# A change to a kernel

A Trainium2 kernel in raw Bass. Each change is traced through the code before it is run; then its result is given, and at the end why.

## The inputs

From the reference program:

~~~python
kernel_name = 'mk_flamingo_gated_d1_seqx_r4_1dc17b'
~~~

The reference program's inputs, by name, type and shape:

~~~text
x: float32 [4, 1024, 256]
ctx_1024: float32 [4, 77, 256]
g_xattn: float32 [1]
g_ffn: float32 [1]
L0_xattn_Wq: float32 [256, 256]
L0_xattn_bq: float32 [256]
L0_xattn_Wk: float32 [256, 256]
L0_xattn_bk: float32 [256]
L0_xattn_Wv: float32 [256, 256]
L0_xattn_bv: float32 [256]
L0_xattn_Wo: float32 [256, 256]
L0_xattn_bo: float32 [256]
L0_ffn_w_router: float32 [256, 8]
L0_ffn_w1: float32 [8, 256, 1024]
L0_ffn_b1: float32 [8, 1024]
L0_ffn_w2: float32 [8, 1024, 256]
L0_ffn_b2: float32 [8, 256]
~~~

## The kernel

This version passes the check below. Parts that the changes do not touch are left out, as marked.

~~~python
from contextlib import ExitStack
import concourse.bass as bass
from concourse import mybir
F32 = mybir.dt.float32
F16 = mybir.dt.float16
BF16 = mybir.dt.bfloat16
I32 = mybir.dt.int32
U32 = mybir.dt.uint32
ALU = mybir.AluOpType
ACT = mybir.ActivationFunctionType
AX = mybir.AxisListType
P = 128
BATCH, SEQ, D = 4, 1024, 256
KEYS = 77
HEADS = 16
DH = D // HEADS
E = 8
HID = 1024
TOKENS = BATCH * SEQ
LN_EPS = 1e-5
KC = D // P
HC = HID // P
PAIR = 2 * P
PAIRS = TOKENS // PAIR
PAIRS_PER_BATCH = SEQ // PAIR
TILES = TOKENS // P
BAND = 2 * DH
BANDS = P // BAND
SCORES = HEADS * KEYS
QUAD = 4 * KEYS
PCH = -(-SCORES // P)
VW = DH + 1
# ... lines 33 to 41 stand in the diff
MAX_TILES = TOKENS * 2 // SLOTS + E - 1
EARLY_TILES = 4
EARLY_PAIRS = 10
LATE_TILES = MAX_TILES - EARLY_TILES
assert EARLY_PAIRS * 4 * 128 > (EARLY_TILES - 1) * SLOTS + E * (SLOTS - 1)
FULL_TILES = MAX_TILES - 2 * (E - 1)
RUNS = 2 * E
REGION = TOKENS + SLOTS
# ... lines 50 to 80 stand in the diff
        return
    eng.wait_ge(sem, value)
def settled(eng, sem, item, per=1, part=None):
    ready(eng, sem, item, per, part)
    eng.nop(nofuse=True)
# ... lines 86 to 92 stand in the diff
    return 0 <= i < TILES
def pipeline(even, odd, first=-2):
    for j in range(first, PAIRS):
        even(j)
        odd(j)
def setup_phase(nc, t, k):
    banks = k.banks
    with ExitStack() as ctx:
        def sb(name, shape, dt=F32):
# ... lines 102 to 108 stand in the diff
        ctx_t = sb("ctx_t", [P, KC, BATCH * KEYS])
        key_hi, key_lo = (sb(n, [P, KC, BATCH * KEYS], F16) for n in ("key_hi", "key_lo"))
        bias_rows = sb("bias_rows", [E * HC + 3 * KC, P])
        head_mask = sb("head_mask", [P, P // DH], F16)
        odd_head = sb("odd_head", [P, 2])
        iota_i = sb("iota_i", [P, E], I32)
# ... lines 115 to 154 stand in the diff
                              t["L0_ffn_b1"].rearrange("e (m p) -> (e m) p", p=P)).then_inc(ld_bias, 16)
                for i, b in enumerate(("bq", "bk")):
                    act.dma_start(bias_rows[n_bias + KC * i:n_bias + KC * (i + 1), :].rearrange(
                        "c (r q) -> c r q", q=BAND),
                        t["L0_xattn_" + b].rearrange("(r c q) -> c r q", c=KC, q=BAND)).then_inc(ld_bias, 16)
# ... lines 160 to 162 left out
                for c in range(KC):
                    act.activation(ctx_t[:, c], banks[:, c, 0:BATCH * KEYS], ACT.Copy).then_inc(ctx_sb, 1)
                act.wait_ge(bias_done, 1)
                act.activation(k.bias_t[:], banks[:, 2, 0:n_bias + 3 * KC], ACT.Copy).then_inc(bias_sb, 1)
                act.wait_ge(bias_sb, 1)
                for c in range(KC):
# ... lines 169 to 183 stand in the diff
                pool.memset(k.ones[:], 1.0).then_inc(made, 1)
                pool.memset(head_mask[:], 1.0).then_inc(made, 1)
                pool.wait_ge(made, 3)
                pool.affine_select(out=k.ident[:], in_=k.ident[:], compare_op=ALU.not_equal, fill=1.0, base=0,
                                   pattern=[[-1, P]], channel_multiplier=1).then_inc(made, 1)
                pool.affine_select(out=k.before[:], in_=k.ones[:], compare_op=ALU.is_gt, fill=0.0, base=0,
                                   pattern=[[1, P]], channel_multiplier=-1).then_inc(made, 1)
                pool.affine_select(out=head_mask[:], in_=head_mask[:], compare_op=ALU.is_ge, fill=0.0, base=0,
                                   pattern=[[-DH, P // DH]], channel_multiplier=1).then_inc(made, 1)
# ... lines 193 to 196 left out
                pool.wait_ge(made, 6)
                pool.affine_select(out=head_mask[:], in_=head_mask[:], compare_op=ALU.is_ge, fill=0.0, base=DH - 1,
                                   pattern=[[DH, P // DH]], channel_multiplier=-1).then_inc(made, 1)
                pool.iota(iota_i[:], pattern=[[1, E]], base=0, channel_multiplier=0).then_inc(made, 1)
                pool.iota(iota_j[:], pattern=[[1, MAX_TILES + 1]], base=0, channel_multiplier=0).then_inc(made, 1)
                pool.iota(k.token_no[:], pattern=[[P, TOKENS // P]], base=0, channel_multiplier=1).then_inc(made, 1)
                pool.memset(k.minus_half[:], -0.5).then_inc(made, 1)
                pool.memset(k.seen[:], 0.0).then_inc(made, 1)
                pool.memset(k.pad_rows[:], 0.0).then_inc(made, 1)
                pool.wait_ge(made, 13)
                pool.iota(k.pad_rows[:, :, ROW - 1:ROW].bitcast(I32), pattern=[[P, SB], [1, 1]], base=TOKENS,
                          channel_multiplier=1).then_inc(made, 1)
                pool.wait_ge(made, 14)
                pool.tensor_copy(k.ident_bf[:], k.ident[:]).then_inc(made, 1)
# ... lines 211 to 223 stand in the diff
                pool.wait_ge(top_made, 2)
                pool.affine_select(out=k.spread_top[0:HEADS], in_=k.spread_top[0:HEADS], compare_op=ALU.is_ge, fill=0.0,
                                   base=0, pattern=[[1, PCH * P]], channel_multiplier=-KEYS).then_inc(top_made, 1)
                pool.wait_ge(top_made, 3)
                pool.affine_select(out=k.spread_top[0:HEADS], in_=k.spread_top[0:HEADS], compare_op=ALU.is_ge, fill=0.0,
                                   base=KEYS - 1, pattern=[[-1, PCH * P]], channel_multiplier=KEYS).then_inc(top_made, 1)
# ... lines 230 to 299 stand in the diff
                pe.wait_ge(ld_ctx, 16)
                for c in range(KC):
                    for b in range(BATCH):
# ... lines 303 to 352 stand in the diff
def tile_exists(tile):
    return not isinstance(tile, int) or 0 <= tile < MAX_TILES
def tile_pipeline(eng, step, first):
    for s in range(first, LOOP_TILES.start):
# ... lines 357 to 361 left out
        step(s // 2, s % 2)
def main_phase(nc, t, k, out, routed):
    S, T, V = k.banks[:, 0:4], k.banks[:, 4:7], k.banks[:, 7]
# ... lines 365 to 371 stand in the diff
    H = k.banks[:, 4:8]
    X_T = NORM
    Y = [PROJ, TURN]
    x_rows = t["x"].rearrange("b s d -> (b s) d").rearrange("(j t p) d -> j p t d", t=2, p=P)
    out_rows = out[0:TOKENS, :].rearrange("(j t p) d -> j p t d", t=2, p=P)
    with ExitStack() as ctx:
        def sb(name, shape, dt=F32):
            return ctx.enter_context(nc.sbuf_tensor(name, shape, dt))
        def sem(name):
            return ctx.enter_context(nc.semaphore(name))
        x_in, prob, row, pos, scat, x_in_ld = k.x_in, k.prob, k.row, k.pos, k.scat, k.x_in_ld
        q_hi, q_lo, x_norm, xn_t = k.q_hi, k.q_lo, k.x_norm, k.xn_t
        stats, mv, var_eps, rstd, neg_mean = k.stats, k.mv, k.var_eps, k.rstd, k.neg_mean
        top, top_t = k.top, k.top_t
        x_res = sb("x_res", [P, 2, 2, D])
        attn_t = sb("attn_t", [P, KC, PAIR])
# ... lines 388 to 394 stand in the diff
        best = sb("best", [P, 2, E])
        best_i = sb("best_i", [P, 2, E], U32)
        l_shift = sb("l_shift", [P, 2, E])
# ... lines 398 to 429 left out
        y = prob_t[:].rearrange("p c n -> p (c n)")[:, 0:2 * SB * D].rearrange("p (i b d) -> p i b d", i=2, b=SB)
        b2_b = k.arena[:, 0:E * D].rearrange("p (e d) -> p e d", e=E)
        meta = sb("meta", [P, 2, SB, E + 1])
        place = sb("place", [P, 2, E])
# ... lines 434 to 440 stand in the diff
            sem(n) for n in ("score_ps", "top_ps", "x2t_ps", "pt_ps", "av_ps", "logit_ps", "ot_ps", "wo_ps", "rank_ps"))
        top_t_sb, x2t_sb, pt_sb, prob_abs, ot_sb, router_exp, w_hi, norm2 = (
            sem(n) for n in ("top_t_sb", "x2t_sb", "pt_sb", "prob_abs", "ot_sb", "router_exp", "w_hi", "norm2"))
        top_sb, den_sb, attn_sb, x2_sb, stats2, router, places = (
            sem(n) for n in ("top_sb", "den_sb", "attn_sb", "x2_sb", "stats2", "router", "places"))
        factors2, res_bo, row_sb, w_lo = (sem(n) for n in ("factors2", "res_bo", "row_sb", "w_lo"))
        ROUTER_OPS = 12
        PLACE_OPS = 5
        count_ps, plan_consts, plan, early_plan = (sem(n) for n in ("count_ps", "plan_consts", "plan", "early_plan"))
        PLAN_OPS = 21
        EARLY_OPS = 15
        b2_ld = sem("b2_ld")
        x_row, row_ld = k.x_row, k.row_ld
        added = [sem(f"added{i}") for i in range(2)]
        xt_done, x_hi_sb, x_lo_sb = sem("xt_done"), sem("x_hi_sb"), sem("x_lo_sb")
        hid_ps, hid_sb, h_hi_sb, h_lo_sb = (sem(n) for n in ("hid_ps", "hid_sb", "h_hi_sb", "h_lo_sb"))
        y_ps, y_bias, y_sb, meta_sb = (sem(n) for n in ("y_ps", "y_bias", "y_sb", "meta_sb"))
        def expert(eng, tile):
            if isinstance(tile, int) and tile < EARLY_TILES:
                eng.wait_ge(early_plan, EARLY_OPS)
            elif isinstance(tile, int) and tile == EARLY_TILES:
                eng.wait_ge(plan, PLAN_OPS)
# ... lines 463 to 465 left out
        with nc.Block() as block:
            @block.sync
            def _(sp):
                def even(j):
# ... lines 470 to 488 stand in the diff
                        ready(sp, x2_st[(j - 1) % 2], (j - 1) // 2 - 1, 16)
                        sp.dma_start(x_res[:, (j - 1) % 2], x_rows[j - 1]).then_inc(x_res_ld[(j - 1) % 2], 16)
                def load_tile(j, pj):
                    ready(sp, xt_done, j - 2)
                    ready(sp, meta_sb, j - 2)
                    load_rows(sp, k, routed, j, pj)
                def step(m, par):
                    j, mj, pj = item(m, par, 2)
                    if isinstance(j, int) and j == FULL_TILES_LOADED:
                        sp.wait_ge(k.pads, 16 * (E + 1))
                    if tile_exists(j):
                        load_tile(j, pj)
                    if isinstance(j, int) and j == EARLY_TILES:
                        for e in range(E):
# ... lines 503 to 509 stand in the diff
                for i in range(ROWS_HELD):
                    sp.wait_ge(scat[i], 64 * len(range(i, EARLY_PAIRS, ROWS_HELD)))
                load_rows(sp, k, routed, 0, 0)
                even(PAIRS)
                odd(PAIRS)
                sp.wait_ge(score_ps, 4 * TILES)
# ... lines 516 to 520 left out
                sp.wait_ge(wo_ps, PAIRS)
# ... lines 522 to 610 left out
                    pool.wait_ge(added[i], 16 * SB * ((MAX_TILES + 1 - i) // 2))
            @block.scalar
            def _(act):
# ... lines 614 to 623 stand in the diff
                    act.activation(top_t[:], MAX_T, ACT.Copy).then_inc(top_t_sb, 1)
                def exponentials(i):
                    ready(act, av_ps, i - 1)
                    for g, (first, n) in enumerate(CHUNK_GROUPS):
                        ready(act, pt_ps, i, 3, g + 1)
                        act.activation(prob_t[:, first:first + n, :].rearrange("p c n -> p (c n)"), T[:, g, 0:n * P],
                                       ACT.Exp, scale=DH ** -0.5).then_inc(pt_sb, 1)
                def copy_normalised(j):
                    ready(act, xt_ps, j)
                    ready(act, q_ps, j - 1)
                    act.activation(xn_t[:].rearrange("p c n -> p (c n)"), NORM, ACT.Copy).then_inc(xt_sb, 1)
# ... lines 635 to 668 left out
                def high_rows(j):
# ... lines 670 to 672 left out
                    act.activation(x_hi.rearrange("p c n -> p (c n)"), X_T, ACT.Copy).then_inc(x_hi_sb, 1)
# ... lines 674 to 682 left out
                def even(j):
                    i = 2 * j
# ... lines 685 to 691 stand in the diff
                        copy_top(i - 1)
                    if follows(j + 1):
                        ready(act, q_ps, j + 1)
                        ready(act, score_ps, i - 1, 4)
                        for c in range(KC):
                            act.activation(q_hi[:, (j + 1) % 2, c], PROJ[:, c * PAIR:(c + 1) * PAIR], ACT.Identity,
                                           bias=k.bias_t[:, n_bias + c:n_bias + c + 1]).then_inc(q_sb, 1)
# ... lines 699 to 702 left out
                    if token_tile(i - 1):
                        exponentials(i - 1)
                def odd(j):
# ... lines 706 to 714 stand in the diff
                    if exists(j):
                        high_half(j, 1)
                    if exists(j + 2):
                        copy_normalised(j + 2)
# ... lines 719 to 1075 left out
            def _(pe):
# ... lines 1077 to 1092 left out
                def scores(i):
# ... lines 1094 to 1096 left out
                    for c in range(KC):
                        for n, (rows, keys) in enumerate(((q_hi, k.keys_hi), (q_hi, k.keys_lo), (q_lo, k.keys_hi))):
                            for r in range(BANDS):
                                band = slice(r * BAND, (r + 1) * BAND)
                                mm = pe.matmul(S[:, r, c * 2 * KEYS:(c + 1) * 2 * KEYS],
                                               rows[band, j % 2, c, tile * P:(tile + 1) * P],
                                               keys[band, b, c].rearrange("p a n -> p (a n)"),
# ... lines 1104 to 1115 stand in the diff
                            ready(pe, prob_abs, i)
                        for c in range(n):
                            pe.matmul(T[:, g, c * P:(c + 1) * P], prob[:, i % 2, (first + c) * P:(first + c + 1) * P],
                                      k.ident[:], is_transpose=True, start=(c == 0), stop=False, skip_group_check=True)
                        if g == 0:
                            ready(pe, top_t_sb, i)
                        for c in range(n):
                            mm = pe.matmul(T[:, g, c * P:(c + 1) * P], k.spread_top[:, (first + c) * P:(first + c + 1) * P],
                                           top_t[:], start=False, stop=(c == n - 1), skip_group_check=True)
                        mm.then_inc(pt_ps, 1)
# ... lines 1126 to 1132 stand in the diff
                        for c in range(start, start + size):
                            first, n = chunk_heads(c)
                            mm = pe.matmul(V[:, first * VW:(first + n) * VW], prob_t[:, c, :], k.v_rows[:, b, c, 0:n * VW],
                                           start=(c == 0), stop=(c == PCH - 1), skip_group_check=True)
                    mm.then_inc(av_ps, 1)
                def turn_pair(dst, src, done):
                    for c in range(KC):
                        for tile in range(2):
                            mm = pe.transpose(dst[:, c * PAIR + tile * P:c * PAIR + (tile + 1) * P],
                                              src[:, tile, c * P:(c + 1) * P], k.ident[:])
                    mm.then_inc(done, 1)
                def turn_normalised(j):
                    ready(pe, norm1, j, 2)
                    ready(pe, xt_sb, j - 1)
                    turn_pair(NORM, x_norm, xt_ps)
# ... lines 1148 to 1159 left out
                def turn_rows(j):
                    ready(pe, norm2, j, 2)
                    ready(pe, ot_sb, min(j + 1, PAIRS - 1), KC)
                    turn_pair(TURN, row[:, j % ROWS_HELD, :, 0:D], x2t_ps)
# ... lines 1164 to 1228 left out
                            second_layer(j, e, pj, b)
                def even(j):
                    i = 2 * j
# ... lines 1232 to 1244 stand in the diff
                        ready(pe, xt_sb, j + 1)
                        for o in range(KC):
                            for c in range(KC):
                                mm = pe.matmul(PROJ[:, o * PAIR:(o + 1) * PAIR], k.wq_t[:, c, o * P:(o + 1) * P],
                                               xn_t[:, c], start=(c == 0), stop=(c == KC - 1))
                        mm.then_inc(q_ps, 1)
                    if exists(j - 2):
                        turn_attention(j - 2)
                    if token_tile(i - 1):
                        turn_probs(i - 1)
                def odd(j):
                    i = 2 * j + 1
# ... lines 1257 to 1262 stand in the diff
                        turn_top(i - 1)
                    ready(pe, prob_abs, min(i, TILES - 1))
                    if exists(j - 3):
                        turn_rows(j - 3)
# ... lines 1267 to 1309 left out
def load_rows(sp, k, routed, tile, par):
    at = sp.value_load(k.row_of[0:1, bass.ds(tile, 1)], min_val=0, max_val=E * REGION)
    sp.dma_start(k.x_row[:, par], routed[bass.ds(at, SLOTS), :].rearrange("(t p) r -> p t r", p=P))\
        .then_inc(k.row_ld[par], 16)
def gated_cross_attention_and_experts(nc, t, out):
    k = Kept()
    with ExitStack() as ctx:
        def sb(name, shape, dt=F32):
            return ctx.enter_context(nc.sbuf_tensor(name, shape, dt))
        k.banks = ctx.enter_context(nc.psum_tensor("banks", [P, 8, 512], F32))
        k.w1_hi, k.w1_lo = (sb(n, [P, E, KC, HID], F16) for n in ("w1_hi", "w1_lo"))
        k.w2_hi, k.w2_lo = (sb(n, [P, E, HC, D], F16) for n in ("w2_hi", "w2_lo"))
        k.ident = sb("ident", [P, P])
        k.ones = sb("ones", [P, P], BF16)
        k.before = sb("before", [P, P], BF16)
        k.bias_t = sb("bias_t", [P, E * HC + 3 * KC])
        k.gates = sb("gates", [P, 2])
        k.expert_no = sb("expert_no", [P, E])
        k.tile_no = sb("tile_no", [P, MAX_TILES + 1])
        k.region_of = sb("region_of", [P, E])
        k.seen = sb("seen", [P, E], BF16)
        k.pad_rows = sb("pad_rows", [P, SB, ROW])
        k.row = sb("row", [P, ROWS_HELD, 2, ROW])
# ... lines 1333 to 1335 left out
        k.row_of = sb("row_of", [P, MAX_TILES + 1], I32)
        k.x_row = sb("x_row", [P, 2, SB, ROW])
        k.row_ld = [ctx.enter_context(nc.semaphore(f"row_ld{i}")) for i in range(2)]
# ... lines 1339 to 1345 stand in the diff
                return attn_ctx.enter_context(nc.sbuf_tensor(name, shape, dt))
            k.wq_t, k.wo_t = (k.x_row[:, i].rearrange("p b r -> p (b r)")[:, 0:KC * D].rearrange(
                "p (c n) -> p c n", c=KC) for i in range(2))
            k.arena = sba("arena", [P, 2 * KC * PAIR + 2 * BATCH * KC * KEYS])
            lent = k.arena[:].bitcast(F16)
            k.keys_hi, k.keys_lo = (
                lent[:, i * BATCH * KC * 2 * KEYS:(i + 1) * BATCH * KC * 2 * KEYS].rearrange(
                    "p (b c i k) -> p b c i k", b=BATCH, c=KC, i=2) for i in range(2))
# ... lines 1354 to 1359 stand in the diff
            k.spread_top = sba("spread_top", [P, PCH * P], BF16)
            k.v_area = sba("v_area", [P, HC * SLOTS])
            k.v_rows = k.v_area[:, 0:BATCH * PCH * VCOLS].rearrange("p (b c n) -> p b c n", b=BATCH, c=PCH)
# ... lines 1363 to 1375 left out
            k.stats1, k.factors1, k.norm1, k.xt_ps, k.xt_sb, k.q_ps, k.q_sb, k.q_lo_sb = (
                attn_ctx.enter_context(nc.semaphore(n))
# ... lines 1378 to 1398 left out
~~~

## The check

Each version is built for the chip and then run in the instruction-level simulator with its race detector on. The run must end, and the outputs must be finite and agree with the reference within bounds. A version can fail by a data race, a semaphore race, a deadlock, NaN or inf, wrong values, a read of memory that it has not written, or a refusal by the build. The simulator fills memory that was never written with NaN and refuses most reads of bytes that still belong to an earlier tile.

## Change 1, to the kernel above

~~~diff
--- before.py
+++ after.py
@@ -33,9 +33,10 @@
 CHUNK_GROUPS = ((0, 4), (4, 4), (8, PCH - 8))
 FACTOR_OPS = (3, 4)
 ROWS_HELD = 3
-POOL_PIECES = 4
-EARLY_PIECES = 13
-LATE_PIECES = 17
+SHIFTS = KEYS + 2 * P
+CHUNK_BANKS = ((4, (1, 3)), (5, (4, 6)), (6, (7, 0, 2)), (7, (5, 8, 9)))
+HEAD_PAIRS = 2
+HALF_LAYER = KC * HID // 2
 VCOLS = 3 * VW
 SLOTS = 256
 SB = SLOTS // P
@@ -50,31 +51,17 @@
 ROUTED = E * REGION + SLOTS
 ROW = D + E + 1
 W_SCALE = 64.0
+LENDING = slice(E - 3, E)
 def chunk_heads(c):
     first = P * c // KEYS
     return first, min((P * c + P - 1) // KEYS, HEADS - 1) - first + 1
 def chunk_rows(c):
     return min(P, SCORES - P * c)
-def value_pieces():
-    pieces = []
-    for h in range(HEADS):
-        row = h * KEYS
-        while row < (h + 1) * KEYS:
-            c = row // P
-            n = min((c + 1) * P, (h + 1) * KEYS) - row
-            pieces.append((h, c, row - h * KEYS, row - c * P, n))
-            row += n
-    return pieces
-def values_with_ones(k):
-    return k.prob[0:KEYS, 1, 0:BATCH * HEADS * VW].rearrange("k (b h w) -> k b h w", b=BATCH, h=HEADS)
-def place_values(eng, k, pieces, placed):
-    for h, c, key, part, n in pieces:
-        col = (h - chunk_heads(c)[0]) * VW
-        eng.dma_start(k.v_rows[part:part + n, :, c, col:col + VW],
-                      values_with_ones(k)[key:key + n, :, h, :]).then_inc(placed, 16)
-def values_placed(eng, k):
-    eng.wait_ge(k.v_placed[0], 16 * (len(value_pieces()) - POOL_PIECES))
-    eng.wait_ge(k.v_placed[1], 16 * POOL_PIECES)
+def load_stage(sp, t, k, j, half):
+    w = (t["L0_ffn_w1"], t["L0_ffn_w2"])[j % 2][j // 2]
+    rows = w.shape[0] // 2
+    sp.dma_start(k.stage[:, half].rearrange("p (c n) -> p c n", n=w.shape[1]),
+                 w[half * rows:(half + 1) * rows].rearrange("(c p) n -> p c n", p=P)).then_inc(k.stage_ld[half], 16)
 def ready(eng, sem, item, per=1, part=None):
     value = item * per + (per if part is None else part)
     if isinstance(value, int) and value <= 0:
@@ -86,7 +73,7 @@
 def exists(pair):
     return 0 <= pair < PAIRS
 def follows(pair):
-    return 0 < pair < PAIRS
+    return HEAD_PAIRS <= pair < PAIRS
 def item(m, par, shift):
     return 2 * m + (par + shift), m + (par + shift) // 2, (par + shift) % 2
 def token_tile(i):
@@ -102,7 +89,7 @@
             return ctx.enter_context(nc.sbuf_tensor(name, shape, dt))
         def sem(name):
             return ctx.enter_context(nc.semaphore(name))
-        lent = k.w1_lo[:].rearrange("p e c n -> p (e c n)").bitcast(F32)
+        lent = k.w1_lo[:, LENDING].rearrange("p e c n -> p (e c n)").bitcast(F32)
         w_raw = lent[:, 0:4 * KC * D].rearrange("p (w c d) -> p w c d", w=4, c=KC)
         wk_t, wv_t = (lent[:, i * KC * D:(i + 1) * KC * D].rearrange("p (c d) -> p c d", c=KC) for i in (4, 5))
         ctx_raw = sb("ctx_raw", [KEYS, BATCH, D])
@@ -115,40 +102,45 @@
         iota_j = sb("iota_j", [P, MAX_TILES + 1], I32)
         bo_b = sb("bo_b", [P, D])
         g_b = sb("g_b", [P, 2])
-        v_aug = values_with_ones(k)
         x_rows = t["x"].rearrange("b s d -> (b s) d").rearrange("(j t p) d -> j p t d", t=2, p=P)
+        x_norm = (k.x_norm, k.x_norm_1)
+        xn_t = (k.xn_t, k.xn_t_1)
+        WK, WV, WQ, WO = 4, 5, 6, 0
+        XT, QT = (3, 7), (2, 6)
         ld_w = [sem(f"ld_w{i}") for i in range(4)]
         ld_ctx, ld_bias, ld_g, ld_bo, ld_wr = (
             sem(n) for n in ("ld_ctx", "ld_bias", "ld_g", "ld_bo", "ld_wr"))
         made = sem("made")
         consts = sem("consts")
         wt_done = sem("wt_done")
-        wt_sb = sem("wt_sb")
+        wk_sb, wq_sb, wv_sb, wo_sb = (sem(n) for n in ("wk_sb", "wq_sb", "wv_sb", "wo_sb"))
         ctx_done, ctx_sb = sem("ctx_done"), sem("ctx_sb")
         bias_done, bias_sb = sem("bias_done"), sem("bias_sb")
         key_done, key_sb = sem("key_done"), sem("key_sb")
-        v_done, v_sb = sem("v_done"), sem("v_sb")
+        v_done = sem("v_done")
         tanh_sb = sem("tanh_sb")
         spread, key_lo_sb = sem("spread"), sem("key_lo_sb")
-        top_made, top_copied = sem("top_made"), sem("top_copied")
+        top_made = sem("top_made")
         n_bias = E * HC
-        weights = ["Wk", "Wv", "Wq", "Wo"]
-        turned = [wk_t, wv_t, k.wq_t, k.wo_t]
-        def spread_keys(dve, half, out, c):
-            for i in range(2):
-                dve.tensor_scalar(out[:, :, c, i], half[:, c].rearrange("p (b k) -> p b k", k=KEYS),
-                                  odd_head[:, i:i + 1], None, ALU.mult).then_inc(spread, 1)
         with nc.Block() as block:
             @block.sync
             def _(sp):
+                def load_weight(i, name):
+                    sp.dma_start(w_raw[:, i], t["L0_xattn_" + name].rearrange("(c p) i -> p c i", p=P))\
+                        .then_inc(ld_w[i], 16)
+                def load_rows(j):
+                    sp.dma_start(k.x_in[:, j % 2], x_rows[j]).then_inc(k.x_in_ld[j % 2], 16)
                 sp.dma_start(ctx_raw[:], t["ctx_1024"].rearrange("b k d -> k b d")).then_inc(ld_ctx, 16)
-                for i, w in enumerate(weights):
-                    sp.dma_start(w_raw[:, i], t["L0_xattn_" + w].rearrange("(c p) i -> p c i", p=P)).then_inc(ld_w[i], 16)
-                for j in range(2):
-                    sp.dma_start(k.x_in[:, j], x_rows[j]).then_inc(k.x_in_ld[j], 16)
-                sp.wait_ge(consts, 2)
-                sp.wait_ge(v_sb, BATCH // 2)
-                place_values(sp, k, value_pieces()[POOL_PIECES:EARLY_PIECES], k.v_placed[0])
+                load_weight(0, "Wk")
+                load_rows(0)
+                load_weight(1, "Wq")
+                load_rows(1)
+                load_weight(2, "Wv")
+                load_weight(3, "Wo")
+                load_stage(sp, t, k, 0, 0)
+                load_stage(sp, t, k, 0, 1)
+                sp.wait_ge(k.norm1, 2)
+                load_rows(2)
             @block.scalar
             def _(act):
                 act.dma_start(bias_rows[0:n_bias, :],
@@ -169,15 +161,34 @@
                     act.wait_ge(key_done, c + 1)
                     act.activation(key_hi[:, c], banks[:, c, 0:BATCH * KEYS], ACT.Identity,
                                    bias=k.bias_t[:, n_bias + KC + c:n_bias + KC + c + 1]).then_inc(key_sb, 1)
+                act.wait_ge(wt_done, 2)
+                for c in range(KC):
+                    act.activation(
+                        k.wq_t[:, c].rearrange("p (o r q) -> p o r q", o=KC, q=BAND),
+                        banks[:, WQ, c * D:(c + 1) * D].rearrange("p (r o q) -> p o r q", o=KC, q=BAND),
+                        ACT.Copy).then_inc(wq_sb, 1)
+                act.wait_ge(k.xt_ps, 1)
+                act.activation(xn_t[0][:].rearrange("p c n -> p (c n)"), banks[:, XT[0]], ACT.Copy).then_inc(k.xt_sb, 1)
+                act.wait_ge(wt_done, 3)
+                act.activation(wv_t.rearrange("p c o -> p (c o)"), banks[:, WV], ACT.Copy).then_inc(wv_sb, 1)
+                act.wait_ge(k.xt_ps, 2)
+                act.activation(xn_t[1].rearrange("p c n -> p (c n)"), banks[:, XT[1]], ACT.Copy).then_inc(k.xt_sb, 1)
                 act.wait_ge(ld_g, 32)
                 act.activation(k.gates[:], g_b[:], ACT.Tanh).then_inc(tanh_sb, 1)
+                for j in range(HEAD_PAIRS):
+                    act.wait_ge(k.q_ps, j + 1)
+                    for c in range(KC):
+                        act.activation(k.q_hi[:, j, c], banks[:, QT[j], c * PAIR:(c + 1) * PAIR], ACT.Identity,
+                                       bias=k.bias_t[:, n_bias + c:n_bias + c + 1]).then_inc(k.q_sb, 1)
+                act.wait_ge(consts, 1)
+                for half in range(2):
+                    act.wait_ge(v_done, half + 1)
+                    act.activation(k.v_aug[:, :, 2 * half:2 * half + 2, 0:DH].rearrange("k h b d -> k b h d"),
+                                   banks[0:KEYS, (WK, WV)[half]].rearrange("k (b h d) -> k b h d", b=2, d=DH),
+                                   ACT.Copy).then_inc(k.v_sb, 1)
+                act.wait_ge(wt_done, 4)
+                act.activation(k.wo_t[:].rearrange("p c o -> p (c o)"), banks[:, WO], ACT.Copy).then_inc(wo_sb, 1)
                 act.wait_ge(ld_wr, 16)
-                act.wait_ge(k.xt_ps, 1)
-                act.activation(k.xn_t[:].rearrange("p c n -> p (c n)"), banks[:, 3], ACT.Copy).then_inc(k.xt_sb, 1)
-                act.wait_ge(k.q_ps, 1)
-                for c in range(KC):
-                    act.activation(k.q_hi[:, 0, c], banks[:, 2, c * PAIR:(c + 1) * PAIR], ACT.Identity,
-                                   bias=k.bias_t[:, n_bias + c:n_bias + c + 1]).then_inc(k.q_sb, 1)
             @block.gpsimd
             def _(pool):
                 pool.memset(k.ident[:], 0.0).then_inc(made, 1)
@@ -211,13 +222,23 @@
                 pool.memset(k.top[:], 0.0).then_inc(made, 1)
                 pool.memset(k.top_t[:], 0.0).then_inc(made, 1)
                 pool.memset(k.prob[:, :, SCORES:PCH * P], 0.0).then_inc(made, 1)
-                pool.wait_ge(k.stats1, 4)
-                pool.tensor_scalar(k.var_eps[:, 0], k.mv[:, 0, :, 1:2], LN_EPS, None, ALU.add).then_inc(k.factors1, 1)
-                pool.tensor_scalar(k.neg_mean[:, 0], k.mv[:, 0, :, 0:1], -1.0, None, ALU.mult).then_inc(k.factors1, 1)
-                pool.wait_ge(k.factors1, 1)
-                pool.tensor_tensor(k.rstd[:, 0], k.var_eps[:, 0],
-                                   k.minus_half[:].unsqueeze(2).to_broadcast([P, 2, 1]), ALU.pow)\
-                    .then_inc(k.factors1, 1)
+                pool.memset(k.shift, 0.0).then_inc(k.shift_made, 1)
+                pool.wait_ge(k.shift_made, 1)
+                pool.affine_select(out=k.shift, in_=k.shift, compare_op=ALU.not_equal, fill=1.0, base=P,
+                                   pattern=[[-1, SHIFTS]], channel_multiplier=1).then_inc(k.shift_made, 1)
+                for j in range(HEAD_PAIRS):
+                    pool.wait_ge(k.stats1, 4 * (j + 1))
+                    pool.tensor_scalar(k.var_eps[:, j], k.mv[:, j, :, 1:2], LN_EPS, None, ALU.add).then_inc(k.factors1, 1)
+                    pool.tensor_scalar(k.neg_mean[:, j], k.mv[:, j, :, 0:1], -1.0, None, ALU.mult).then_inc(k.factors1, 1)
+                    pool.wait_ge(k.factors1, FACTOR_OPS[0] * j + 1)
+                    pool.tensor_tensor(k.rstd[:, j], k.var_eps[:, j],
+                                       k.minus_half[:].unsqueeze(2).to_broadcast([P, 2, 1]), ALU.pow)\
+                        .then_inc(k.factors1, 1)
+                pool.wait_ge(k.factors1, FACTOR_OPS[0] * HEAD_PAIRS)
+                pool.wait_ge(k.norm1, 2)
+                for tile in range(2):
+                    pool.tensor_scalar(x_norm[1][:, tile], k.x_in[:, 1, tile], k.neg_mean[:, 1, tile, 0:1],
+                                       k.rstd[:, 1, tile, 0:1], ALU.add, ALU.mult).then_inc(k.norm1, 1)
                 pool.memset(k.spread_top[:], 0.0).then_inc(top_made, 1)
                 pool.wait_ge(top_made, 1)
                 pool.memset(k.spread_top[0:HEADS], -1.0).then_inc(top_made, 1)
@@ -230,70 +251,62 @@
                 pool.wait_ge(top_made, 4)
                 for part in range(1, 3):
                     pool.dma_start(k.spread_top[part * HEADS:(part + 1) * HEADS], k.spread_top[0:HEADS])\
-                        .then_inc(top_copied, 16)
-                pool.wait_ge(consts, 2)
-                pool.wait_ge(v_sb, BATCH // 2)
-                place_values(pool, k, value_pieces()[0:POOL_PIECES], k.v_placed[1])
-                pool.wait_ge(top_copied, 32)
+                        .then_inc(k.top_copied, 16)
             @block.vector
             def _(dve):
-                dve.memset(k.v_rows, 0.0).then_inc(consts, 1)
-                dve.memset(v_aug, 1.0).then_inc(consts, 1)
-                dve.wait_ge(made, 9)
-                dve.tensor_copy(k.expert_no[:], iota_i[:]).then_inc(consts, 1)
-                dve.tensor_copy(k.tile_no[:], iota_j[:]).then_inc(consts, 1)
-                dve.wait_ge(consts, 4)
-                dve.tensor_scalar(k.region_of[:], k.expert_no[:], float(REGION), None, ALU.mult).then_inc(consts, 1)
-                dve.tensor_reduce(odd_head[:], head_mask[:].rearrange("p (h i) -> p i h", i=2), AX.X, ALU.add)\
-                    .then_inc(consts, 1)
-                def copy_turned(i):
-                    dve.wait_ge(wt_done, i + 1)
-                    if i % 2:
-                        dve.tensor_copy(turned[i][:].rearrange("p c o -> p (c o)"), banks[:, 4 + i, :]).then_inc(wt_sb, 1)
-                        return
-                    for c in range(KC):
-                        copy = dve.tensor_copy(
-                            turned[i][:, c].rearrange("p (o r q) -> p o r q", o=KC, q=BAND),
-                            banks[:, 4 + i, c * D:(c + 1) * D].rearrange("p (r o q) -> p o r q", o=KC, q=BAND))
-                    copy.then_inc(wt_sb, 1)
+                dve.memset(k.v_aug[:, :, :, DH:VW], 1.0).then_inc(consts, 1)
+                def spread_keys(half, out, c):
+                    for i in range(2):
+                        dve.tensor_scalar(out[:, :, c, i], half[:, c].rearrange("p (b k) -> p b k", k=KEYS),
+                                          odd_head[:, i:i + 1], None, ALU.mult).then_inc(spread, 1)
                 def key_low_half(c):
                     dve.wait_ge(key_sb, c + 1)
                     dve.scalar_tensor_tensor(key_lo[:, c], banks[:, c, 0:BATCH * KEYS],
                                              k.bias_t[:, n_bias + KC + c:n_bias + KC + c + 1], key_hi[:, c],
                                              ALU.add, ALU.subtract).then_inc(key_lo_sb, 1)
-                for i in range(2):
-                    copy_turned(i)
-                dve.wait_ge(k.x_in_ld[0], 16)
-                for tile in range(2):
-                    dve.bn_stats(k.stats[:, 0, tile], k.x_in[:, 0, tile]).then_inc(k.stats1, 1)
-                dve.wait_ge(k.stats1, 2)
-                for tile in range(2):
-                    dve.bn_aggr(k.mv[:, 0, tile], k.stats[:, 0, tile]).then_inc(k.stats1, 1)
+                def row_statistics(j):
+                    dve.wait_ge(k.x_in_ld[j], 16)
+                    for tile in range(2):
+                        dve.bn_stats(k.stats[:, j, tile], k.x_in[:, j, tile]).then_inc(k.stats1, 1)
+                    dve.wait_ge(k.stats1, 4 * j + 2)
+                    for tile in range(2):
+                        dve.bn_aggr(k.mv[:, j, tile], k.stats[:, j, tile]).then_inc(k.stats1, 1)
+                dve.wait_ge(made, 9)
+                dve.tensor_copy(k.expert_no[:], iota_i[:]).then_inc(consts, 1)
+                dve.tensor_copy(k.tile_no[:], iota_j[:]).then_inc(consts, 1)
+                dve.wait_ge(consts, 3)
+                dve.tensor_scalar(k.region_of[:], k.expert_no[:], float(REGION), None, ALU.mult).then_inc(consts, 1)
+                dve.tensor_reduce(odd_head[:], head_mask[:].rearrange("p (h i) -> p i h", i=2), AX.X, ALU.add)\
+                    .then_inc(consts, 1)
+                dve.wait_ge(wt_done, 1)
+                for c in range(KC):
+                    dve.tensor_copy(
+                        wk_t[:, c].rearrange("p (o r q) -> p o r q", o=KC, q=BAND),
+                        banks[:, WK, c * D:(c + 1) * D].rearrange("p (r o q) -> p o r q", o=KC, q=BAND))\
+                        .then_inc(wk_sb, 1)
+                for j in range(HEAD_PAIRS):
+                    row_statistics(j)
                 key_low_half(0)
-                dve.wait_ge(consts, 6)
-                spread_keys(dve, key_hi, k.keys_hi, 0)
+                dve.wait_ge(consts, 5)
+                spread_keys(key_hi, k.keys_hi, 0)
                 dve.wait_ge(k.factors1, 3)
                 for tile in range(2):
-                    dve.tensor_scalar(k.x_norm[:, tile], k.x_in[:, 0, tile], k.mv[:, 0, tile, 0:1],
+                    dve.tensor_scalar(x_norm[0][:, tile], k.x_in[:, 0, tile], k.mv[:, 0, tile, 0:1],
                                       k.rstd[:, 0, tile, 0:1], ALU.subtract, ALU.mult).then_inc(k.norm1, 1)
                 key_low_half(1)
-                copy_turned(2)
                 dve.wait_ge(key_lo_sb, KC)
-                spread_keys(dve, key_hi, k.keys_hi, 1)
-                for pair in range(BATCH // 2):
-                    dve.wait_ge(v_done, pair + 1)
-                    dve.tensor_copy(v_aug[:, 2 * pair:2 * pair + 2, :, 0:DH].rearrange("k b h d -> k (b h) d"),
-                                    banks[0:KEYS, 4 + pair, :].rearrange("k (a d) -> k a d", d=DH)).then_inc(v_sb, 1)
-                    spread_keys(dve, key_lo, k.keys_lo, pair)
-                copy_turned(3)
-                dve.wait_ge(k.q_sb, KC)
+                spread_keys(key_hi, k.keys_hi, 1)
                 for c in range(KC):
-                    dve.scalar_tensor_tensor(k.q_lo[:, 0, c], banks[:, 2, c * PAIR:(c + 1) * PAIR],
-                                             k.bias_t[:, n_bias + c:n_bias + c + 1], k.q_hi[:, 0, c],
-                                             ALU.add, ALU.subtract).then_inc(k.q_lo_sb, 1)
+                    spread_keys(key_lo, k.keys_lo, c)
                 dve.wait_ge(tanh_sb, 1)
                 dve.wait_ge(ld_bo, 16)
                 dve.tensor_scalar(k.gated_bo[:], bo_b[:], k.gates[:, 0:1], None, ALU.mult).then_inc(consts, 1)
+                for j in range(HEAD_PAIRS):
+                    dve.wait_ge(k.q_sb, KC * (j + 1))
+                    for c in range(KC):
+                        dve.scalar_tensor_tensor(k.q_lo[:, j, c], banks[:, QT[j], c * PAIR:(c + 1) * PAIR],
+                                                 k.bias_t[:, n_bias + c:n_bias + c + 1], k.q_hi[:, j, c],
+                                                 ALU.add, ALU.subtract).then_inc(k.q_lo_sb, 1)
             @block.tensor
             def _(pe):
                 pe.wait_ge(made, 4)
@@ -303,50 +316,57 @@
                         mm = pe.transpose(banks[:, c, b * KEYS:(b + 1) * KEYS], ctx_raw[:, b, c * P:(c + 1) * P],
                                           k.ident[0:KEYS, 0:KEYS])
                 mm.then_inc(ctx_done, 1)
-                def turn_weight(i):
+                def turn_weight(i, bank):
                     pe.wait_ge(ld_w[i], 16)
                     for c in range(KC):
                         for o in range(KC):
-                            mm = pe.transpose(banks[:, 4 + i, c * D + o * P:c * D + (o + 1) * P],
+                            mm = pe.transpose(banks[:, bank, c * D + o * P:c * D + (o + 1) * P],
                                               w_raw[:, i, o, c * P:(c + 1) * P], k.ident[:])
                     mm.then_inc(wt_done, 1)
-                for i in range(2):
-                    turn_weight(i)
+                def turn_rows(j):
+                    pe.wait_ge(k.norm1, 2 * (j + 1))
+                    for c in range(KC):
+                        for tile in range(2):
+                            mm = pe.transpose(banks[:, XT[j], c * PAIR + tile * P:c * PAIR + (tile + 1) * P],
+                                              x_norm[j][:, tile, c * P:(c + 1) * P], k.ident[:])
+                    mm.then_inc(k.xt_ps, 1)
+                def project_queries(j):
+                    pe.wait_ge(k.xt_sb, j + 1)
+                    for o in range(KC):
+                        for c in range(KC):
+                            mm = pe.matmul(banks[:, QT[j], o * PAIR:(o + 1) * PAIR], k.wq_t[:, c, o * P:(o + 1) * P],
+                                           xn_t[j][:, c], start=(c == 0), stop=(c == KC - 1))
+                    mm.then_inc(k.q_ps, 1)
+                turn_weight(0, WK)
                 pe.wait_ge(ld_bias, 64)
                 pe.transpose(banks[:, 2, 0:n_bias + 3 * KC], bias_rows[:],
                              k.ident[0:n_bias + 3 * KC, 0:n_bias + 3 * KC]).then_inc(bias_done, 1)
                 pe.wait_ge(ctx_sb, KC)
-                pe.wait_ge(wt_sb, 1)
+                pe.wait_ge(wk_sb, KC)
                 for o in range(KC):
                     for c in range(KC):
                         mm = pe.matmul(banks[:, o, 0:BATCH * KEYS], wk_t[:, c, o * P:(o + 1) * P], ctx_t[:, c],
                                        start=(c == 0), stop=(c == KC - 1))
                     mm.then_inc(key_done, 1)
-                turn_weight(2)
-                pe.wait_ge(k.norm1, 2)
-                for c in range(KC):
-                    for tile in range(2):
-                        mm = pe.transpose(banks[:, 3, c * PAIR + tile * P:c * PAIR + (tile + 1) * P],
-                                          k.x_norm[:, tile, c * P:(c + 1) * P], k.ident[:])
-                mm.then_inc(k.xt_ps, 1)
-                pe.wait_ge(wt_sb, 2)
-                for pair in range(BATCH // 2):
+                turn_weight(1, WQ)
+                turn_rows(0)
+                turn_weight(2, WV)
+                pe.wait_ge(wq_sb, KC)
+                pe.wait_ge(bias_sb, 1)
+                project_queries(0)
+                turn_rows(1)
+                project_queries(1)
+                pe.wait_ge(wv_sb, 1)
+                for half in range(2):
                     for j in range(2):
-                        b = 2 * pair + j
+                        b = 2 * half + j
                         for c in range(KC):
-                            mm = pe.matmul(banks[0:KEYS, 4 + pair, j * D:(j + 1) * D],
+                            mm = pe.matmul(banks[0:KEYS, (WK, WV)[half], j * D:(j + 1) * D],
                                            ctx_t[:, c, b * KEYS:(b + 1) * KEYS], wv_t[:, c],
                                            start=(c == 0), stop=(c == KC - 1))
                     mm.then_inc(v_done, 1)
-                turn_weight(3)
-                pe.wait_ge(k.xt_sb, 1)
-                pe.wait_ge(wt_sb, 3)
-                pe.wait_ge(bias_sb, 1)
-                for o in range(KC):
-                    for c in range(KC):
-                        mm = pe.matmul(banks[:, 2, o * PAIR:(o + 1) * PAIR], k.wq_t[:, c, o * P:(o + 1) * P],
-                                       k.xn_t[:, c], start=(c == 0), stop=(c == KC - 1))
-                mm.then_inc(k.q_ps, 1)
+                pe.wait_ge(key_lo_sb, 1)
+                turn_weight(3, WO)
 LOOP_TILES = range(6, MAX_TILES - 3 - (MAX_TILES - 3) % 2)
 FULL_TILES_LOADED = 7
 assert EARLY_TILES <= FULL_TILES_LOADED <= min(FULL_TILES, LOOP_TILES.start + 2)
@@ -365,7 +385,6 @@
     PROJ, TURN, NORM, ROUTE = (S[:, i] for i in range(4))
     MAX_T = T[:, 2, PAIR:PAIR + P // 2].bitcast(BF16)
     n_bias = E * HC
-    HALF_LAYER = KC * HID // 2
     NT = LATE_TILES + 1
     HID_BANKS = 4
     PER = HC // HID_BANKS
@@ -388,7 +407,7 @@
         x2_t = sb("x2_t", [P, KC, PAIR])
         prob_t = sb("prob_t", [P, PCH, P])
         attn = sb("attn", [P, 2, D])
-        stage = sb("stage", [P, 2, HALF_LAYER])
+        stage, stage_ld = k.stage, k.stage_ld
         den = sb("den", [P, 2, HEADS])
         offset = sb("offset", [P, 2, 1])
         logits = sb("logits", [P, 2, E])
@@ -434,7 +453,7 @@
         placed = sb("placed", [P, 2, 2, E])
         x_res_ld = [sem(f"x_res_ld{i}") for i in range(2)]
         x2_st = [sem(f"x2_st{i}") for i in range(2)]
-        stage_ld = [sem(f"stage_ld{i}") for i in range(2)]
+        chunk_ps, v_rows_sb = sem("chunk_ps"), sem("v_rows_sb")
         stats1, factors1, norm1, xt_ps, xt_sb, q_ps, q_sb, q_lo_sb = (
             k.stats1, k.factors1, k.norm1, k.xt_ps, k.xt_sb, k.q_ps, k.q_sb, k.q_lo_sb)
         score_ps, top_ps, x2t_ps, pt_ps, av_ps, logit_ps, ot_ps, wo_ps, rank_ps = (
@@ -470,19 +489,13 @@
                     if exists(j - 3):
                         ready(sp, x2_sb, j - 3)
                         sp.dma_start(out_rows[j - 3], x_res[:, (j - 3) % 2]).then_inc(x2_st[(j - 3) % 2], 16)
-                    if exists(j + 3) and j + 3 >= 2:
+                    if exists(j + 3) and j + 3 > HEAD_PAIRS:
                         ready(sp, norm1, j + 1, 2)
                         sp.dma_start(x_in[:, (j + 3) % 2], x_rows[j + 3]).then_inc(x_in_ld[(j + 3) % 2], 16)
-                    if exists(j):
-                        w = (t["L0_ffn_w1"], t["L0_ffn_w2"])[j % 2][j // 2]
-                        rows = w.shape[0] // 2
+                    if exists(j) and j > 0:
                         for half in range(2):
                             ready(sp, w_lo, j - 1, 2, half + 1)
-                            sp.dma_start(stage[:, half].rearrange("p (c n) -> p c n", n=w.shape[1]),
-                                         w[half * rows:(half + 1) * rows].rearrange("(c p) n -> p c n", p=P))\
-                                .then_inc(stage_ld[half], 16)
-                    if j == 0:
-                        place_values(sp, k, value_pieces()[LATE_PIECES:], k.v_placed[0])
+                            load_stage(sp, t, k, j, half)
                 def odd(j):
                     if exists(j - 1):
                         ready(sp, norm2, j - 3, 2)
@@ -503,7 +516,6 @@
                             at = sp.value_load(k.pad_at[0:1, e:e + 1], min_val=0, max_val=E * REGION - SLOTS)
                             sp.dma_start(routed[bass.ds(at, SLOTS), :].rearrange("(t p) r -> p t r", p=P),
                                          k.pad_rows[:]).then_inc(k.pads, 16)
-                place_values(sp, k, value_pieces()[EARLY_PIECES:LATE_PIECES], k.v_placed[0])
                 pipeline(even, odd)
                 sp.wait_ge(early_plan, EARLY_OPS)
                 sp.wait_ge(q_ps, PAIRS)
@@ -614,10 +626,21 @@
                 def absolute_scores(i):
                     ready(act, score_ps, i, 4)
                     ready(act, pt_ps, i - 2, 3)
-                    if i == 1:
-                        values_placed(act, k)
                     act.activation(prob[:, i % 2, 0:SCORES].rearrange("p (q n) -> p q n", q=4), S[:, :, 0:QUAD], ACT.Abs)\
                         .then_inc(prob_abs, 1)
+                def copy_chunks(turn):
+                    n = sum(len(chunks) for _, chunks in CHUNK_BANKS[:2 * turn])
+                    for bank, chunks in CHUNK_BANKS[2 * turn:2 * turn + 2]:
+                        at = 0
+                        for c in chunks:
+                            heads = chunk_heads(c)[1]
+                            n += 1
+                            act.wait_ge(chunk_ps, n)
+                            act.activation(
+                                k.v_rows[:, :, c, 0:heads * VW].rearrange("p b (n w) -> p b n w", w=VW),
+                                k.banks[:, bank, at:at + heads * BATCH * VW].rearrange(
+                                    "p (n b w) -> p b n w", n=heads, w=VW), ACT.Copy).then_inc(v_rows_sb, 1)
+                            at += heads * BATCH * VW
                 def copy_top(i):
                     ready(act, top_ps, i)
                     ready(act, pt_ps, i - 1, 3)
@@ -685,7 +708,7 @@
                     if exists(j):
                         absolute_scores(i)
                     if j == 0:
-                        copy_normalised(1)
+                        copy_chunks(0)
                     if exists(j - 3):
                         normalise_row(j - 3)
                     if token_tile(i - 1):
@@ -706,9 +729,12 @@
                     i = 2 * j + 1
                     if exists(j):
                         absolute_scores(i)
+                    if j == 0:
+                        copy_chunks(1)
+                        copy_top(i - 1)
                     if exists(j):
                         high_half(j, 0)
-                    if token_tile(i - 1):
+                    if j > 0 and token_tile(i - 1):
                         copy_top(i - 1)
                     if exists(j - 3):
                         copy_rows(j - 3)
@@ -1104,12 +1130,30 @@
                                                start=(n == 0), stop=(n == 2))
                                 if c == KC - 1 and n == 2:
                                     mm.then_inc(score_ps, 1)
+                def place_values(turn):
+                    if turn == 0:
+                        pe.wait_ge(k.v_sb, BATCH // 2)
+                        pe.wait_ge(k.shift_made, 2)
+                    for bank, chunks in CHUNK_BANKS[2 * turn:2 * turn + 2]:
+                        at = 0
+                        for c in chunks:
+                            first, heads = chunk_heads(c)
+                            for h in range(first, first + heads):
+                                move = P + P * c - KEYS * h
+                                mm = pe.matmul(k.banks[:, bank, at:at + BATCH * VW], k.shift[:, move:move + P],
+                                               k.v_aug[:, h].rearrange("k b w -> k (b w)"), start=True, stop=True,
+                                               skip_group_check=True)
+                                at += BATCH * VW
+                            mm.then_inc(chunk_ps, 1)
                 def turn_top(i):
                     ready(pe, top_sb, i, 3)
                     ready(pe, pt_sb, i - 1, 3)
                     pe.transpose(MAX_T, top[:, i % 2].bitcast(BF16).rearrange("p (h b) -> p h b", b=2)[:, :, 1],
                                  k.ident_bf[:]).then_inc(top_ps, 1)
                 def turn_probs(i):
+                    if i == 0:
+                        pe.wait_ge(v_rows_sb, PCH)
+                        pe.wait_ge(k.top_copied, 32)
                     for g, (first, n) in enumerate(CHUNK_GROUPS):
                         ready(pe, pt_sb, i - 1, 3, g + 1)
                         if g == 0:
@@ -1126,7 +1170,7 @@
                 def values(i):
                     b = i // 2 // PAIRS_PER_BATCH
                     if i == 0:
-                        values_placed(pe, k)
+                        pe.wait_ge(v_rows_sb, PCH)
                     ready(pe, attn_sb, i - 1)
                     for g, (start, size) in enumerate(CHUNK_GROUPS):
                         ready(pe, pt_sb, i, 3, g + 1)
@@ -1232,13 +1276,13 @@
                     score_banks_free(i)
                     if exists(j):
                         scores(i)
+                    if j == 0:
+                        place_values(0)
                     if token_tile(i - 2):
                         values(i - 2)
                     if token_tile(i - 1):
                         turn_top(i - 1)
                     ready(pe, prob_abs, min(i, TILES - 1))
-                    if j == 0:
-                        turn_normalised(1)
                     if exists(j - 4):
                         ranks(j - 4)
                     if follows(j + 1):
@@ -1257,6 +1301,8 @@
                     score_banks_free(i)
                     if exists(j):
                         scores(i)
+                    if j == 0:
+                        place_values(1)
                     if token_tile(i - 2):
                         values(i - 2)
                     if token_tile(i - 1):
@@ -1339,7 +1385,10 @@
         k.pads = ctx.enter_context(nc.semaphore("pads"))
         k.scat = [ctx.enter_context(nc.semaphore(f"scat{i}")) for i in range(ROWS_HELD)]
         k.x_in_ld = [ctx.enter_context(nc.semaphore(f"x_in_ld{i}")) for i in range(2)]
-        k.v_placed = [ctx.enter_context(nc.semaphore(f"v_placed{i}")) for i in range(2)]
+        k.stage_ld = [ctx.enter_context(nc.semaphore(f"stage_ld{i}")) for i in range(2)]
+        k.v_sb, k.top_copied, k.shift_made = (
+            ctx.enter_context(nc.semaphore(n)) for n in ("v_sb", "top_copied", "shift_made"))
+        k.stage = sb("stage", [P, 2, HALF_LAYER])
         routed = nc.dram_tensor("routed", [ROUTED, ROW], F32, kind="Internal").ap()
         with ExitStack() as attn_ctx:
             def sba(name, shape, dt=F32):
@@ -1354,6 +1403,13 @@
             k.q_hi, k.q_lo = (
                 lent[:, 2 * BATCH * KC * 2 * KEYS + i * 2 * KC * PAIR:2 * BATCH * KC * 2 * KEYS + (i + 1) * 2 * KC * PAIR]
                 .rearrange("p (i c n) -> p i c n", i=2, c=KC) for i in range(2))
+            lent = k.w2_lo[:, LENDING].rearrange("p e c n -> p (e c n)").bitcast(F32)
+            n_aug = HEADS * BATCH * VW
+            k.v_aug = lent[0:KEYS, 0:n_aug].rearrange("k (h b w) -> k h b w", h=HEADS, b=BATCH)
+            k.shift = lent[0:KEYS, n_aug:n_aug + SHIFTS]
+            k.x_norm_1, k.xn_t_1 = (
+                lent[:, n_aug + SHIFTS + i * 2 * D:n_aug + SHIFTS + (i + 1) * 2 * D].rearrange("p (a n) -> p a n", a=2)
+                for i in range(2))
             k.ident_bf = sba("ident_bf", [P, P], BF16)
             k.top = sba("top", [P, 2, P])
             k.top_t = sba("top_t", [P, P], BF16)
~~~

### Trace

1. The diff in order.
 - Constants: SHIFTS = 77+256 = 333, CHUNK_BANKS, HEAD_PAIRS = 2, HALF_LAYER = 1024. The piece constants go.
 - LENDING = experts 5..7. The DMA value placement goes and `load_stage` arrives. `follows` starts at pair 2.
 - Setup: `lent` moves to the last three experts of w1_lo. Banks are WK 4, WV 5, WQ 6, WO 0, XT (3,7), QT (2,6). The semaphores wk_sb, wq_sb, wv_sb, wo_sb replace wt_sb. Two pairs are normalised and projected in setup.
 - Main: place_values on PE, copy_chunks on ACT, new waits, stage 0 loaded early.
 - Allocation: stage, v_aug, shift, x_norm_1 and xn_t_1, the last four lent from w2_lo.

2. Lent space. w1_lo[:, 5:8] holds 3·2·1024 fp16 = 12288 B = 3072 fp32. w_raw takes 4·2·256 = 2048, and wk_t and wv_t take 512 each, ending at 3072: exact. w2_lo[:, 5:8] holds 3·8·256 fp16 = 3072 fp32. n_aug = 16·4·17 = 1088, plus 333 = 1421, plus 2·512 = 2445. It fits. Views: `xn_t_1` is "(a n)" with a = 2, n = 256, matching KC × PAIR.

3. Do the lent bytes get overwritten too early? `load_stage` picks `(w1, w2)[j % 2][j // 2]`, so experts 5 to 7 convert at pairs 10 to 15, long after place_values at pair 0. Setup and main are separate Blocks in the printed shape. The converting lines for w_lo are left out, but experts go in order of j.

4. SP in setup: ctx, weights, rows 0 and 1, stage 0 halves, then `wait_ge(k.norm1, 2)` and load_rows(2) into x_in[:, 0]. Question: does x_in[:, 0] have another reader after norm1 = 2? bn_stats of pair 0 fed stats1, which precedes factors1 = 3, which precedes norm1. norm1 increments: DVE two for pair 0, then Pool two after `pool.wait_ge(k.norm1, 2)`. So 2 means pair 0 only. In main, `j + 3 > HEAD_PAIRS`: j = -2 gives 1, skipped; j = -1 gives 2, skipped; j = 0 gives 3, waiting norm1 ≥ 4 before x_in[:, 1]. Pair 1 normalised means 4. Consistent.

5. Statistics semaphores. DVE: stats1 for j = 0 reaches 4, then j = 1 waits x_in_ld[1] ≥ 16, counts to 6, waits `4*j + 2` = 6, then 8. Pool waits 4 then 8. factors1: var_eps 1, neg_mean 2, wait 1, pow 3; then 4, 5, wait `3*1+1` = 4, pow 6. Question: can wait 1 be met by neg_mean before var_eps finished? Same Pool queue, and that pair of increments with a wait of 1 stood in the passing code. For j = 1, wait 4 can only be met after the first three plus one more, and Pool's FIFO puts var_eps first. DVE waits factors1 ≥ 3: could two of j = 0 plus j = 1's var_eps reach 3 without pow? Pool's instructions are queued in order; the sequencer reaches j = 1 only after stats1 ≥ 8. Pool increments are in-order per engine in the same style as before; closed, with the residual that Pool completes in FIFO order.

6. x_in_ld[0] gets 16 for pair 0, then 16 for pair 2 after norm1 ≥ 2, which follows DVE's wait of 16. No ambiguous increment.

7. Bank use on PE in setup.
 - Context transposes to banks 0, 1; WK to 4; bias to 2; keys to 0, 1 after ctx_sb = 2. ACT copied banks 0 and 1 before ctx_sb, so ordered.
 - WQ to 6, turn_rows(0) to 3, WV to 5: first uses.
 - project_queries(0) writes bank 2 after `bias_sb` ≥ 1 and wq_sb = 2. turn_rows(1) writes 7. project_queries(1) writes 6: ACT read it for wq_sb, waited.
 - Values write banks 4 and 5. Bank 4 was read by DVE's wk copy (wk_sb waited); bank 5 by ACT's wv copy (wv_sb waited).
 - `turn_weight(3, WO)` writes bank 0 after key_lo_sb ≥ 1. key_low_half(0) reads bank 0 after key_sb ≥ 1, so ACT's key_hi 0 is also done. Closed.

8. Deadlock in setup. ACT order: keys, wq (wt_done 2), xt_ps 1, wt_done 3, xt_ps 2, tanh, q_ps 1 and 2, v, wo. PE: turn_rows(0) waits norm1 ≥ 2 from DVE, after key_low_half(0) (needs key_sb 1) and factors1 3. Pool's memsets precede, and `consts` is 1 from DVE's first memset. PE turn_rows(1) waits norm1 4: Pool waits factors1 6, norm1 2. DVE row_statistics(1) before key_low_half: needs only DMA. PE project_queries(1) waits xt_sb 2: ACT needs wt_done 3, already issued. No cycle. `act.wait_ge(consts, 1)`: the memset is DVE's first increment, so 1 covers the ones column.

9. Banks 2 and 6 have two readers, ACT and DVE. ACT writes q_hi both chunks of bank QT[0] before q_sb reaches 2; DVE waits `KC*(j+1)`. For j = 0, q_sb ≥ 2 means both ACT reads of bank 2 done; ACT then reads bank 6 for j = 1, DVE reads bank 2. For keys: DVE key_low_half(c) after key_sb c+1, ACT on another bank. Closed.

10. v_aug operands: ACT output `k.v_aug[:, :, 2h:2h+2, 0:DH]` rearranged "k h b d -> k b h d", input "k (b h d)" with b = 2, d = 16 giving h = 16 (512 columns). Shapes [77,2,16,16] match. It writes 0..15, the memset writes column 16.

11. Shift matrix. affine_select value = base + p − col = 128 + p − s; not_equal keeps 0, so ones lie at s = p + 128. lhsT = shift[:, move:move+128] with output row m: s = move + m = p + 128, so m = p − move + 128 = p − 128c + 77h. Correct: key p of head h lands in row 77h + p − 128c. move range: c = 0, h = 1: 128 − 77 = 51; c = 1, h = 1: 179; c = 9, h = 14: 128 + 1152 − 1078 = 202; h = 15: 125. Largest would be chunk offset up to 76: 204 + 128 = 332 ≤ 333. Lowest: head starting at row 127: 1. Inside. Pool reads its own memset after shift_made ≥ 1.

12. Chunk layout. Heads per chunk: c0 0–1 (2), c1 rows 128–255: 1–3 (3), c2 256–383: 3–4 (2), c3 384–511: 4–6 (3), c4 512–639: 6–8 (3), c5 640–767: 8–9 (2), c6 768–895: 9–11 (3), c7 896–1023: 11–13 (3), c8 1024–1151: 13–14 (2), c9 1152–1231: 14–15 (2). BATCH·VW = 68. Bank 4: 6·68 = 408; bank 5 (4,6): 408; bank 6 (7,0,2): 7·68 = 476; bank 7 (5,8,9): 6·68 = 408. All ≤ 512. Ten chunks, each once. Each matmul has start=True, so disjoint columns do not accumulate; cleared bits do not harm completed columns.

13. Unused columns of v_rows: chunks with 2 heads leave columns 34..50 unwritten, and the memset is gone. `values` uses `v_rows[:, b, c, 0:n * VW]`, n the same head count, so nothing unwritten is read. Rows of chunk 9 past 80 are written as zeros.

14. Accumulation in V was unchanged.

15. Main-loop PSUM hazards. place_values(0) writes banks 4, 5, then place_values(1) 6, 7. copy_chunks(0) on ACT reads bank 4 (chunks 1, 3) waiting chunk_ps 1. Question: does ACT read bank 4 while PE still writes bank 4 for chunk 3? `act.wait_ge(chunk_ps, n)` with n = 1 lets ACT copy chunk 1 while PE runs chunk 3's matmuls into the same bank 4, columns 204 on, all quadrants. PE has no wait between chunk 1's increment and chunk 3's first matmul. The Trainium skill's PSUM page says TensorE writing while ScalarE reads one bank × quadrant collides even at disjoint columns.

16. Can anything order them? PE's only waits in place_values are v_sb and shift_made, both at turn 0's start. ACT's copy_chunks sits behind absolute_scores(0), which waits score_ps 4 and takes a [128, 1232] activation. At (219 + N)/1.2 cold, fp32 streaming of 68 columns, six matmuls for bank 4 plus six for bank 5 last at most a few µs; the Abs pass takes 186 + 0.833·1232 ≈ 1212 ns after scores end. So bank 4's six matmuls may finish first, but timing is not a semaphore. At turn 1 the ACT queue again has absolute_scores(1) in front. Whether the race detector judges by bank or by bytes is not stated on any printed line.

17. The bytes themselves are ordered: each chunk's columns are copied after its own increment, on an in-order PE. Reuse of the banks: `turn_top` writes MAX_T in bank 6 at even(1)/odd(0). odd(0): place_values(1) writes bank 6, then turn_top(0) writes bank 6 columns 256 to 319, which hold chunk 0 and 2 data (columns 204 to 475). Its waits are top_sb 3 and nothing on v_rows_sb. Does a line order it after ACT's copies of bank 6? The `pe.wait_ge(v_rows_sb, PCH)` stands in turn_probs(0), and even(1) calls turn_top(1) after turn_probs(0).

18. turn_probs(0) comes in even(1) or odd(0)? In odd(j) with i = 1, the printed lines are values, turn_top(i − 1) = turn_top(0), `ready(pe, prob_abs, 1)`, turn_rows; lines 1267 on are left out. So turn_top(0) follows place_values(1) with only top_sb waited. top_sb comes from DVE's reduction of tile 0's scores, not from ACT's chunk copies. ACT in odd(0) does absolute_scores(1), copy_chunks(1), then copy_top(0).

19. Running it: PE issues 13 matmuls into banks 6 and 7, then the transpose to bank 6 columns 256..319, as bf16 pairs, once top_sb ≥ 3 (tile 0's score reductions, likely long done). ACT waits chunk_ps 5, 6, 7 and so on and is still copying bank 4 or 6. So chunk 0 (columns 204..339) is overwritten or read unordered. Do lines 1258–1262 hold a guard? The hunk prints turn_top(i − 1) directly after values, and turn_top's body is fully printed: no wait on v_rows_sb. ready(pt_sb, −1) is skipped.

20. Correction to the severity: within odd(0) the even(0) call skipped turn_top(−1), so this is the first. The overlap is in bytes, not just the bank, so a race detector needs no bank rule to see it.

21. Forecast: the setup head is carefully ordered, while main has PE's transpose into MAX_T unordered against ACT's reads of bank 6, plus same-bank overlap on 4 to 7. A data race is the first failure expected; finite wrong values would follow otherwise.

Verdict before the run: it fails with a data race (chance of passing: 12 in 100).

### Result

The version failed with a data race.

~~~text
PsumBankConflict: PSUM bank conflict (core 0): Activation READ(banks) and the earlier PE WRITE(banks) both use PSUM bank 4, partitions 0-31, and nothing orders them: the earlier instruction is PE instruction #83 and engine Activation is only synchronized with PE instructions through #80.
Prior Instruction I-5454 :  PE Matmult out=[dt.float32@banks_set+2388:[[4096, 128], [1, 68]]] in=[dt.float32@w2_lo_set+5528:[[8192, 77], [1, 68]], dt.float32@w2_lo_set+6258:[[8192, 77], [1, 128]]] start_tensor_calc=True stop_tensor_calc=True tile_size=(128, 128) tile_position=(0, 0)  update:S[chunk_ps]++1
Current Instruction I-1670 : ACT Activation wait:S[chunk_ps]>=1 out=[dt.float32@v_area_set+51:[[2048, 128], [510, 4], [1, 51]]] in=[dt.float32@banks_set+2048:[[4096, 128], [17, 4], [68, 3], [1, 17]], 0, 1, 0] func=ActivationFunctionType.Copy  update:S[v_rows_sb]++1
~~~

## Trying a fix

Step 15 found this: ACT's bank 4 copy waits `chunk_ps` 1, reaching PE #80, while chunk 3 writes through #83. Each copy must await its bank's last chunk. Steps 17 to 19 found the related slip: `turn_top(0)` needs `v_rows_sb` at `PCH` before writing bank 6.

~~~diff
--- before.py
+++ after.py
@@ -633,8 +633,8 @@
                     for bank, chunks in CHUNK_BANKS[2 * turn:2 * turn + 2]:
                         at = 0
+                        n += len(chunks)
+                        act.wait_ge(chunk_ps, n)
                         for c in chunks:
                             heads = chunk_heads(c)[1]
-                            n += 1
-                            act.wait_ge(chunk_ps, n)
                             act.activation(
                                 k.v_rows[:, :, c, 0:heads * VW].rearrange("p b (n w) -> p b n w", w=VW),
@@ -1147,4 +1147,6 @@
                             mm.then_inc(chunk_ps, 1)
                 def turn_top(i):
+                    if i == 0:
+                        pe.wait_ge(v_rows_sb, PCH)
                     ready(pe, top_sb, i, 3)
                     ready(pe, pt_sb, i - 1, 3)
~~~

The copies now wait for counts 2, 4, 7 and 10, so no later placement writes the bank being read. `turn_top(0)` starts after all ten copies. PE has issued both placements by then, and ACT copies them before waiting on `top_ps`, so the new wait makes no cycle in the printed code. The left-out pair 0 and pair 1 lines may still hide another fault, such as a count that the two head pairs shifted. Chance of passing: 83 in 100.

The patched version passed the check.

The run confirms both waits pass with no deadlock; neither hunk was tested alone, and it was not run on a chip. The patch cures the fault, giving up overlap between a bank's first copies and its later placements. "must await": PE could instead wait before each later chunk. "needs `v_rows_sb` at `PCH`": a count of seven already covers bank 6's three copies; ten adds bank 7's three, which `turn_probs(0)` awaits anyway. No other printed place needs mending.

## Why change 1 failed

Disjoint columns do not help, because the rule goes by bank and partition group. The message applies it, and the Trainium skill's PSUM page gives it for a TensorE write against a ScalarE read. Before the change, DMAs placed the values from `prob` in SBUF, so this step put no PE write and ACT read in one bank.

On a chip, overlapping accesses raise `PSUM_COLLISION` and readers mostly get wrong data. Nothing but timing, not run, keeps them apart.

The trace in hindsight. Step 15 decided it. Step 16 left open whether the detector judges by bank; the message settles that it does.

Step 17, "hold chunk 0 and 2 data": columns 256 to 319 hold chunk 0 only (204 to 339); chunk 2 starts at 340. Step 19 uses the right chunk. Step 11, "Lowest: head starting at row 127: 1": the largest start offset within a chunk is 105 (head 13 in chunk 7), so the lowest move is 23; still in range.

Step 21 names the `turn_top` hazard ahead of the bank overlap; the message reports bank 4. That second hazard was reported by no run; the patched version adds a wait against it. Steps 18 and 19 rest on left-out DVE lines for `top_sb`.

To carry over. When a change packs several matmul results into one PSUM bank and another engine drains them piece by piece, check that no drain can run beside a later write to the same bank in the same 32-partition quadrant. Also check that the next writer there is ordered after the drains.
